# A change to a kernel

A Trainium2 kernel in Tile for eight cores. Each change is traced through the code before it is run; then its result is given, and at the end why.

## The inputs

From the reference program:

~~~python
kernel_name = 'mk_seq_preln_d1_jaxref_r8_b5619e'
_drawn_inputs = setup_float32
def setup_float32(seed: int=0):
    np.random.seed(seed)
    _w = jnp.asarray
    def _L0_attn_setup():
        import jax, jax.numpy as jnp
        import numpy as np
        NUM_HEADS = 16
        key = jax.random.key(0)
        ks = jax.random.split(key, 9)
        B, S, D = (2, 256, 256)
        scale = 1.0 / np.sqrt(D).astype(np.float32)
        x = jax.random.normal(ks[0], (B, S, D), jnp.float32)
        wq = jax.random.normal(ks[1], (D, D), jnp.float32) * scale
        wk = jax.random.normal(ks[2], (D, D), jnp.float32) * scale
        wv = jax.random.normal(ks[3], (D, D), jnp.float32) * scale
        wo = jax.random.normal(ks[4], (D, D), jnp.float32) * scale
        bq = jax.random.normal(ks[5], (D,), jnp.float32) * 0.02
        bk = jax.random.normal(ks[6], (D,), jnp.float32) * 0.02
        bv = jax.random.normal(ks[7], (D,), jnp.float32) * 0.02
        bo = jax.random.normal(ks[8], (D,), jnp.float32) * 0.02
        return {'x': x, 'wq': wq, 'bq': bq, 'wk': wk, 'bk': bk, 'wv': wv, 'bv': bv, 'wo': wo, 'bo': bo}
    _L0_attn_in = _L0_attn_setup()
    def _L0_ffn_setup():
        import jax, jax.numpy as jnp
        import numpy as np
        NUM_EXPERTS = 64
        TOP_K = 8
        HIDDEN = 256
        INTER = 128
        key = jax.random.key(0)
        k1, k2, k3, k4 = jax.random.split(key, 4)
        scale = 1.0 / np.sqrt(HIDDEN)
        hidden_states = jax.random.normal(k1, (4, 256, HIDDEN), dtype=jnp.float32)
        gate_w = jax.random.normal(k2, (NUM_EXPERTS, HIDDEN), dtype=jnp.float32) * scale
        w13 = jax.random.normal(k3, (NUM_EXPERTS, 2 * INTER, HIDDEN), dtype=jnp.float32) * scale
        w2 = jax.random.normal(k4, (NUM_EXPERTS, HIDDEN, INTER), dtype=jnp.float32) * (1.0 / np.sqrt(INTER))
        return {'hidden_states': hidden_states, 'gate_w': gate_w, 'w13': w13, 'w2': w2}
    _L0_ffn_in = _L0_ffn_setup()
    _d = {'L0_attn_x': _L0_attn_in['x'], 'L0_attn_wq': _L0_attn_in['wq'], 'L0_attn_bq': _L0_attn_in['bq'], 'L0_attn_wk': _L0_attn_in['wk'], 'L0_attn_bk': _L0_attn_in['bk'], 'L0_attn_wv': _L0_attn_in['wv'], 'L0_attn_bv': _L0_attn_in['bv'], 'L0_attn_wo': _L0_attn_in['wo'], 'L0_attn_bo': _L0_attn_in['bo'], 'L0_ffn_gate_w': _L0_ffn_in['gate_w'], 'L0_ffn_w13': _L0_ffn_in['w13'], 'L0_ffn_w2': _L0_ffn_in['w2']}
    _x0 = _d['L0_attn_x']
    _d['L0_attn_x'] = jax.random.normal(jax.random.fold_in(jax.random.key(0), 1), (8, 256, 256), dtype=_x0.dtype)
    del _x0
    return _d
def setup_float32(seed=0):
    import zlib
    import numpy as np
    out = dict(_drawn_inputs(seed))
    spreads = {}
    factors = {'L0_attn_bq': 8.0, 'L0_attn_bk': 8.0, 'L0_attn_bv': 2.694, 'L0_attn_bo': 2.777}
    for name, (base, spread) in spreads.items():
        noise = np.random.default_rng([zlib.crc32(name.encode()), seed]).standard_normal(out[name].shape)
        drawn = base * np.exp(spread * noise) if base else spread * noise
        out[name] = jnp.asarray(drawn.astype(out[name].dtype))
    for name, factor in factors.items():
        out[name] = (out[name] * factor).astype(out[name].dtype)
    return out
def setup_inputs():
    return {k: jnp.asarray(v).astype(jnp.bfloat16) for k, v in setup_float32(0).items()}
~~~

## The kernel

This version passes the check below.

~~~python
import concourse.bass as bass
import concourse.tile as tile
from concourse import mybir
from concourse.masks import make_identity
from contextlib import ExitStack
ALL = ("core_a", "core_b", "hbm")
GROUPS = [list(range(8))]
BF = mybir.dt.bfloat16
F32 = mybir.dt.float32
I32 = mybir.dt.int32
AF = mybir.ActivationFunctionType
OP = mybir.AluOpType
AX = mybir.AxisListType
ENG = {mybir.EngineType.PE, mybir.EngineType.Activation, mybir.EngineType.DVE}
CAP = 32
OVT = 32
KOV = 3
def input_shard_spec():
    return {"L0_attn_x": (ALL, None, None)}
def kernel(tc: tile.TileContext, ins: dict, outs: list) -> None:
    nc = tc.nc
    out = outs[0]
    x_d = ins["L0_attn_x"]
    w13_d = ins["L0_ffn_w13"].ap()
    w2_d = ins["L0_ffn_w2"].ap()
    with ExitStack() as es:
        one = es.enter_context(tc.sbuf_pool(name="one", bufs=1))
        work = es.enter_context(tc.sbuf_pool(name="work", bufs=2))
        hp = es.enter_context(tc.sbuf_pool(name="hp", bufs=8))
        psum = es.enter_context(tc.psum_pool(name="psum", bufs=2))
        def pb_(name, dt=F32, tag="b", bufs=6):
            return psum.tile([128, 512 if dt == F32 else 1024], dt, name=name, tag=tag, bufs=bufs)
        def pl_(name, dt=F32):
            return pb_(name, dt, "l", 2)
        def T(shape, dt, name):
            return one.tile(shape, dt, name=name)
        def vcopy(o, i):
            nc.vector.tensor_copy(o, i)
        def acopy(o, i):
            nc.scalar.copy(out=o, in_=i)
        nc.scalar.preload_act_table_set("natural_log_exp_and_others")
        x_sb = T([128, 2, 256], BF, "x_sb")
        wqk = T([128, 2, 2, 256], BF, "wqk")
        wvo = T([128, 2, 2, 256], BF, "wvo")
        brow = T([1, 4, 256], BF, "brow")
        gw = T([64, 256], BF, "gw")
        w13 = T([128, 8, 2, 256], BF, "w13")
        w2 = T([128, 8, 2, 128], BF, "w2")
        wload = lambda n: ins["L0_attn_" + n].ap().rearrange("(t p) d -> p t d", p=128)
        nc.sync.dma_start(out=x_sb[:], in_=x_d[0].rearrange("(t p) d -> p t d", p=128))
        nc.scalar.dma_start(out=wqk[:, 0], in_=wload("wq"))
        pid = nc.sync.partition_id()
        nc.scalar.dma_start(out=wqk[:, 1], in_=wload("wk"))
        for i, n in enumerate(("bq", "bk")):
            nc.scalar.dma_start(out=brow[:, i], in_=ins["L0_attn_" + n][:].unsqueeze(0))
        nc.sync.dma_start(out=wvo[:, 0], in_=wload("wv"))
        for h in range(2):
            nc.sync.dma_start(out=w13[:, 4 * h:4 * h + 4],
                              in_=w13_d[bass.ds(pid * 8 + 4 * h, 4)].rearrange("e (g p) h -> p e g h", p=128))
        nc.sync.dma_start(out=wvo[:, 1], in_=wload("wo"))
        nc.sync.dma_start(out=w2[:], in_=w2_d[bass.ds(pid * 8, 8)].rearrange("e (p t) i -> p e t i", t=2))
        eps = T([128, 1], F32, "eps")
        nc.gpsimd.memset(eps[:], 1e-5)
        ident = T([128, 128], BF, "ident")
        make_identity(nc, ident[:])
        wqkT = T([128, 2, 2, 16, 32], BF, "wqkT")
        bpad = T([1, 2, 16, 32], BF, "bpad")
        ones = T([128, 128], BF, "ones")
        nc.gpsimd.memset(ones[:], 1.0)
        wz = T([128, 512], BF, "wz")
        nc.vector.memset(wz[:], 0.0)
        nc.vector.memset(wqkT[:], 0.0)
        nc.vector.memset(bpad[:], 0.0)
        cmask = T([128, 128], BF, "cmask")
        nc.gpsimd.affine_select(out=cmask[:], in_=ones[:], compare_op=OP.is_ge, fill=0.0, base=0,
                                pattern=[[1, 128]], channel_multiplier=-1)
        vaug = T([128, 2, 16, 17], BF, "vaug")
        for i, n in ((2, "bv"), (3, "bo")):
            nc.gpsimd.dma_start(out=brow[:, i], in_=ins["L0_attn_" + n][:].unsqueeze(0))
        nc.gpsimd.dma_start(out=gw[:], in_=ins["L0_ffn_gate_w"][:, :])
        nc.gpsimd.memset(vaug[:, :, :, 16:17], 1.0)
        iota1 = T([128, 32], BF, "iota1")
        nc.gpsimd.iota(iota1[:], pattern=[[1, 32]], base=1, channel_multiplier=0, allow_small_or_imprecise_dtypes=True)
        iota4 = T([128, 32, 4], BF, "iota4")
        nc.gpsimd.iota(iota4[:], pattern=[[1, 32], [0, 4]], base=1, channel_multiplier=0, allow_small_or_imprecise_dtypes=True)
        revp = T([1, 64], F32, "revp")
        nc.gpsimd.iota(revp[:], pattern=[[1, 64]], base=1, channel_multiplier=0, allow_small_or_imprecise_dtypes=True)
        xn = T([128, 2, 256], BF, "xn")
        xnT = T([128, 2, 256], BF, "xnT")
        wvoT = T([128, 2, 2, 256], BF, "wvoT")
        bcol = T([128, 8], F32, "bcol")
        qkT = T([128, 2, 4, 256], BF, "qkT")
        pT = T([128, 16, 384], BF, "pT")
        x1 = T([128, 2, 256], F32, "x1")
        xn2 = T([128, 2, 256], BF, "xn2")
        xn2T = T([128, 2, 256], BF, "xn2T")
        gwT = T([128, 2, 64], BF, "gwT")
        w13T = T([128, 2, 8, 256], BF, "w13T")
        w2T = T([128, 8, 256], BF, "w2T")
        attn = T([128, 2, 256], BF, "attn")
        attnT = T([128, 2, 256], BF, "attnT")
        def tps(ps, srcs, width=128):
            for i, s in enumerate(srcs):
                nc.tensor.transpose(ps[: s.shape[1], width * i:width * i + s.shape[0]], s,
                                    ident[: s.shape[0], : s.shape[0]])
        def quad(src):
            return [src[:, t, 128 * k:128 * k + 128] for k in range(2) for t in range(2)]
        def transpose_act(src, dst, engs):
            for t in range(2):
                ps = pb_("tp", BF)
                tps(ps, [src[:, t, 128 * k:128 * k + 128] for k in range(2)])
                engs[t](dst[:, :, 128 * t:128 * t + 128], ps[:, 0:256].rearrange("p (k c) -> p k c", k=2))
        def heat(n):
            if n:
                heater = pb_("heater")
            for i in range(n):
                nc.tensor.matmul(heater[:], lhsT=wz[:, 0:128], rhs=wz[:], start=True, stop=True)
        def ln_bn(st, x, t):
            nc.vector.bn_stats(out=st[:, t], in_=x[:, t, :])
        def ln_new():
            return work.tile([128, 2, 6], F32, name="st", tag="st")
        def ln_stats(st, nmr=None):
            mv = work.tile([128, 2, 2], F32, name="mv", tag="mv")
            rs = work.tile([128, 2], F32, name="rs", tag="rs")
            for t in range(2):
                nc.vector.bn_aggr(out=mv[:, t], in_=st[:, t])
            if nmr is not None:
                nc.gpsimd.tensor_scalar(nmr[:], mv[:, 1, 0:1], -1.0, None, op0=OP.mult)
            nc.scalar.activation(rs[:], mv[:, :, 1], AF.Ln, bias=eps[:])
            nc.scalar.activation(rs[:], rs[:], AF.Exp, scale=-0.5)
            return mv, rs
        def ln_apply(x, o, mv, rs):
            for t in range(2):
                nc.vector.tensor_scalar(o[:, t, :], x[:, t, :], mv[:, t, 0:1], rs[:, t:t + 1], op0=OP.subtract, op1=OP.mult)
        def bias_cols():
            pb = pb_("pb")
            for i in range(8):
                nc.tensor.matmul(pb[:, i:i + 1],
                                 lhsT=bpad[:, i // 4, 4 * (i % 4):4 * (i % 4) + 4, :].rearrange("p h d -> p (h d)"),
                                 rhs=ones[0:1, 0:1], start=True, stop=True)
            vcopy(bcol[:], pb[:, 0:8])
        def proj(g):
            pq = [pl_("pq"), pl_("pk")]
            for w in range(2):
                for k in range(2):
                    nc.tensor.matmul(pq[w][:, 0:256],
                                     lhsT=wqkT[:, w, k, 4 * g:4 * g + 4, :].rearrange("p h d -> p (h d)"),
                                     rhs=xnT[:, k], start=(k == 0), stop=(k == 1))
            nc.vector.tensor_scalar(qkT[:, 0, g], pq[0][:, 0:256], bcol[:, g:g + 1], None, op0=OP.add)
            if g == 0:
                nc.scalar.activation(qkT[:, 1, g], pq[1][:, 0:256], AF.Identity, bias=bcol[:, 4 + g:5 + g])
            else:
                nc.vector.tensor_scalar(qkT[:, 1, g], pq[1][:, 0:256], bcol[:, 4 + g:5 + g], None, op0=OP.add)
        def wvo_prep(w, eng):
            ps = pb_("tpv", BF)
            tps(ps, quad(wvo[:, w]))
            eng(wvoT[:, w].rearrange("p k c -> p (k c)"), ps[:, 0:512])
        def vproj(t):
            pv = pb_("pv")
            nc.tensor.matmul(pv[:, 0:256], lhsT=ones[0:1, :], rhs=brow[:, 2], start=True, stop=False)
            for k in range(2):
                nc.tensor.matmul(pv[:, 0:256], lhsT=xnT[:, k, 128 * t:128 * t + 128], rhs=wvoT[:, 0, k], start=False, stop=(k == 1))
            vcopy(vaug[:, t, :, 0:16], pv[:, 0:256].rearrange("p (h d) -> p h d", d=16))
        w13b = [(e, g, k) for e in range(8) for k in range(2) for g in range(2)]
        def wprep_t(i):
            ps = pb_("tpw", BF)
            if i < 4:
                tps(ps, [w13[:, e, g, 128 * k:128 * k + 128] for e, g, k in w13b[8 * i:8 * i + 8]])
            elif i < 6:
                tps(ps, [w2[:, e, t] for e in range(4 * i - 16, 4 * i - 12) for t in range(2)])
            else:
                tps(ps, [gw[:, 128 * k:128 * k + 128] for k in range(2)], width=64)
            return ps
        def wprep_e(i, ps, eng):
            if i < 4:
                eng(w13T[:, :, 2 * i:2 * i + 2, :].rearrange("p k e c -> p e k c"),
                    ps[:].rearrange("p (e k c) -> p e k c", e=2, k=2))
            elif i < 6:
                eng(w2T[:, 4 * i - 16:4 * i - 12, :].rearrange("p e c -> p (e c)"), ps[:])
            else:
                eng(gwT[:].rearrange("p k c -> p (k c)"), ps[:, 0:128])
        def wprep_h(i, ps, h, eng):
            if i < 4:
                eng(w13T[:, :, 2 * i + h, :], ps[:, 512 * h:512 * h + 512].rearrange("p (k c) -> p k c", k=2))
            else:
                e = 4 * i - 16 + 2 * h
                eng(w2T[:, e:e + 2, :].rearrange("p e c -> p (e c)"), ps[:, 512 * h:512 * h + 512])
        def wprep(i, eng):
            wprep_e(i, wprep_t(i), eng)
        def scores(g, js=range(4)):
            for j in js:
                ps = pb_("sc")
                b = 32 * j
                nc.tensor.matmul(ps[:, 0:256], lhsT=qkT[b:b + 32, 1, g, 0:128], rhs=qkT[b:b + 32, 0, g, :],
                                 start=True, stop=True, tile_position=(b, 0))
                nc.tensor.matmul(ps[:, 256:384], lhsT=qkT[b:b + 32, 1, g, 128:256], rhs=qkT[b:b + 32, 0, g, 128:256],
                                 start=True, stop=True, tile_position=(b, 0))
                nc.scalar.activation(pT[:, 4 * g + j, :], ps[:, 0:384], AF.Exp, scale=0.25)
        def masks(g, eng=nc.vector):
            for h0 in (4 * g, 4 * g + 2):
                diag = pT[:, h0:h0 + 2, :].rearrange("p h (b c) -> p h b c", c=128)[:, :, 0::2, :]
                eng.tensor_mul(diag, diag, cmask[:].unsqueeze(1).unsqueeze(1).to_broadcast([128, 2, 2, 128]))
        def pvm(g, po):
            for h in range(4 * g, 4 * g + 4):
                c = 17 * h
                nc.tensor.matmul(po[0][:, c:c + 17], lhsT=pT[:, h, 0:128], rhs=vaug[:, 0, h, :], start=True, stop=True)
            for h in range(4 * g, 4 * g + 4):
                c = 17 * h
                nc.tensor.matmul(po[1][:, c:c + 17], lhsT=pT[:, h, 128:256], rhs=vaug[:, 0, h, :], start=True, stop=False)
                nc.tensor.matmul(po[1][:, c:c + 17], lhsT=pT[:, h, 256:384], rhs=vaug[:, 1, h, :], start=False, stop=True)
        rec = T([128, 2, 16], F32, "rec")
        def residual(t):
            pps = pb_("pp%d" % t)
            nc.tensor.matmul(pps[:, 0:256], lhsT=ones[0:1, :], rhs=brow[:, 3], start=True, stop=False)
            nc.tensor.matmul(pps[:, 0:256], lhsT=ident[:], rhs=x_sb[:, t], start=False, stop=False)
            return pps
        def normalize(po, t):
            pr = po[t][:, 0:272].rearrange("p (h d) -> p h d", d=17)
            nc.vector.reciprocal(rec[:, t], pr[:, :, 16])
            nc.vector.tensor_mul(attn[:, t].rearrange("p (h d) -> p h d", d=16), pr[:, :, 0:16],
                                 rec[:, t].unsqueeze(2).to_broadcast([128, 16, 16]))
        def tp2(src, dst, t, eng):
            ps = pb_("tp", BF)
            tps(ps, [src[:, t, 128 * k:128 * k + 128] for k in range(2)])
            eng(dst[:, :, 128 * t:128 * t + 128], ps[:, 0:256].rearrange("p (k c) -> p k c", k=2))
        def oproj(pps, st, t):
            o = pps[:, 0:256]
            for k in range(2):
                nc.tensor.matmul(o, lhsT=attnT[:, k, 128 * t:128 * t + 128], rhs=wvoT[:, 1, k], start=False, stop=(k == 1))
            nc.vector.bn_stats(out=st[:, t], in_=o)
        S = T([128, 2, 2, 8, 32, 4], BF, "S")
        Sc = T([128, 2, 2, 8, 32, 4], BF, "Sc")
        ST = T([128, 2, 2, 8, 128], BF, "ST")
        PC = [(t, g) for t in range(2) for g in range(2)]
        snd = {p: T([128, 8, 2, 128], BF, "snd%d%d" % p) for p in PC}
        rcv = {p: T([128, 8, 2, 16, 2, 4], BF, "rcv%d%d" % p) for p in PC}
        ret = {p: T([128, 8, 256], BF, "ret%d%d" % p) for p in PC}
        rr = {p: T([128, 8, 256], BF, "rr%d%d" % p) for p in PC}
        y = T([128, 2, 256], BF, "y")
        every = [T([128, 8, 256], BF, "every%d" % t) for t in range(2)]
        A2A = "R P S F -> S P R F"
        AG = "R P F -> S P R F"
        def spread(src, t, g):
            return src[:, t].rearrange("p (r g j) -> p g r j", g=2, j=4)[:, g].unsqueeze(2).to_broadcast([128, 8, 32, 4])
        def slots(t, g, hs=(0, 8)):
            a, b = hs
            nc.vector.tensor_tensor(S[:, t, g, a:b], spread(posm, t, g)[:, a:b],
                                    iota4[:].unsqueeze(1).to_broadcast([128, b - a, 32, 4]), op=OP.is_equal)
        def gather_mm(t, g, engs):
            for h in range(2):
                for k in range(2):
                    ps = pb_("pgx")
                    nc.tensor.matmul(ps[:], lhsT=xn2[:, t, 128 * k:128 * k + 128],
                                     rhs=S[:, t, g, 4 * h:4 * h + 4].rearrange("p r c j -> p (r c j)"), start=True, stop=True)
                    engs[2 * h + k](snd[t, g][:, 4 * h:4 * h + 4, k], ps[:].rearrange("p (r s) -> p r s", r=4))
        good = T([128, 2, 2, 16], BF, "good")
        gcnt = T([1, 1], I32, "gcnt")
        def check_mark(t):
            nc.gpsimd.tensor_scalar(good[:, 0, t], rec[:, t], 1e-30, None, op0=OP.is_ge)
            nc.gpsimd.tensor_scalar(good[:, 1, t], rec[:, t], 1e20, None, op0=OP.is_le)
        def check_sums():
            pc = pl_("pc")
            nc.tensor.matmul(pc[0:1, 0:64], lhsT=ones[:, 0:1], rhs=good[:].rearrange("p a t h -> p (a t h)"), start=True, stop=True)
            with nc.allow_low_precision("integer counts"):
                nc.vector.tensor_reduce(gcnt[:], pc[0:1, 0:64], axis=AX.X, op=OP.add)
        call = T([128, 2, 64], BF, "call")
        msk = T([128, 2, 64], BF, "msk")
        posm = T([128, 2, 64], BF, "posm")
        m8 = T([128, 2, 8], F32, "m8")
        zp = T([128, 2, 64], F32, "zp")
        ex = T([128, 2, 64], F32, "ex")
        nm = T([128, 2], F32, "nm")
        sm = T([128, 2], F32, "sm")
        rc = T([128, 2], F32, "rc")
        te = lambda ap: ap.rearrange("p t e -> p (t e)")
        def ln2(st, mv, rs, t):
            nc.vector.bn_aggr(out=mv[:, t], in_=st[:, t])
            nc.scalar.activation(rs[:, t:t + 1], mv[:, t, 1:2], AF.Ln, bias=eps[:])
            nc.scalar.activation(rs[:, t:t + 1], rs[:, t:t + 1], AF.Exp, scale=-0.5)
        def logits(t):
            p = pl_("pl")
            for k in range(2):
                nc.tensor.matmul(p[:, 0:64], lhsT=xn2T[:, k, 128 * t:128 * t + 128], rhs=gwT[:, k], start=(k == 0), stop=(k == 1))
            return p
        def top_max(p, t):
            nc.vector.max(out=m8[:, t], in_=p[:, 0:64])
        def top_rest(p, t):
            nc.vector.match_replace(out=zp[:, t], in_to_replace=m8[:, t], in_values=p[:, 0:64], imm_value=-3.0e38)
        def top_mask(p, t):
            nc.vector.tensor_tensor(msk[:, t], zp[:, t], p[:, 0:64], op=OP.not_equal)
            pp = pb_("ppos")
            nc.tensor.matmul(pp[:, 0:64], lhsT=cmask[:], rhs=msk[:, t], start=True, stop=True)
            return pp
        def place(pp, t):
            nc.vector.tensor_mul(posm[:, t], pp[:, 0:64], msk[:, t])
        def softmax(p, t):
            nc.gpsimd.tensor_scalar(nm[:, t:t + 1], m8[:, t, 0:1], -1.0, None, op0=OP.mult)
            nc.scalar.activation(ex[:, t], p[:, 0:64], AF.Exp, bias=nm[:, t:t + 1], accum_out=sm[:, t:t + 1])
            nc.gpsimd.tensor_mul(ex[:, t], ex[:, t], msk[:, t])
        warm = T([1, 1], F32, "warm")
        def weights():
            nc.vector.reciprocal(rc[:], sm[:])
            nc.vector.tensor_mul(call[:], ex[:], rc[:].unsqueeze(2).to_broadcast([128, 2, 64]))
        def tail(po, first=False):
            st = ln_new()
            mv = work.tile([128, 2, 2], F32, name="mv", tag="mv")
            rs = work.tile([128, 2], F32, name="rs", tag="rs")
            pps = [residual(0)]
            for t in range(2):
                normalize(po, t)
                if first:
                    check_mark(t)
            if first:
                wprep(6, acopy)
            tp2(attn, attnT, 0, acopy)
            if first:
                p2 = wprep_t(2)
            tp2(attn, attnT, 1, acopy)
            oproj(pps[0], st, 0)
            pps.append(residual(1))
            ln2(st, mv, rs, 0)
            oproj(pps[1], st, 1)
            if first:
                check_sums()
                wprep_h(2, p2, 0, acopy)
            ln2(st, mv, rs, 1)
            for t in range(2):
                nc.vector.tensor_scalar(xn2[:, t, :], pps[t][:, 0:256], mv[:, t, 0:1], rs[:, t:t + 1], op0=OP.subtract, op1=OP.mult)
            if first:
                heat(2)
            tp2(xn2, xn2T, 0, vcopy)
            for t in range(2):
                acopy(x1[:, t], pps[t][:, 0:256])
            if first:
                wprep_h(2, p2, 1, acopy)
        with tc.manual_schedule(engines=ENG):
            heat(7)
            pw = []
            for w in range(2):
                ps = pb_("wtp", BF)
                tps(ps, quad(wqk[:, w]))
                pw.append(ps[:, 0:512].rearrange("p (a b) -> p a b", a=4))
            def wevac(w, k, eng):
                eng(wqkT[:, w, k, :, 0:16], pw[w][:, 2 * k:2 * k + 2].rearrange("p t (h d) -> p (t h) d", d=16))
            st = ln_new()
            for t in range(2):
                ln_bn(st, x_sb, t)
            mv, rs = ln_stats(st)
            ln_apply(x_sb, xn, mv, rs)
            wevac(0, 0, acopy)
            wevac(0, 1, acopy)
            vcopy(bpad[:, :, :, 0:16], brow[:, 0:2].rearrange("p w (h d) -> p w h d", d=16))
            wevac(1, 0, vcopy)
            transpose_act(xn, xnT, [acopy, vcopy])
            wevac(1, 1, acopy)
            bias_cols()
            proj(0)
            wvo_prep(0, vcopy)
            heat(1)
            scores(0, (0, 1))
            proj(1)
            scores(0, (2, 3))
            vproj(0)
            scores(1, (0, 1))
            proj(2)
            scores(1, (2, 3))
            vproj(1)
            scores(2, (0, 1))
            proj(3)
            masks(0, nc.gpsimd)
            scores(2, (2, 3))
            masks(1, nc.gpsimd)
            wprep(0, vcopy)
            scores(3, (0, 1))
            po = [pl_("po0"), pl_("po1")]
            pvm(0, po)
            scores(3, (2, 3))
            masks(2)
            pvm(1, po)
            wvo_prep(1, acopy)
            pvm(2, po)
            masks(3)
            wprep(1, acopy)
            pvm(3, po)
            tail(po, True)
        ngood = nc.values_load(gcnt[0:1, 0:1], min_val=0, max_val=8192)
        with tc.If(ngood < 8192):
            mx = T([128, 2, 4], F32, "mx")
            mpad = T([128, 2, 128], BF, "mpad")
            nc.vector.memset(mpad[:], 0.0)
            pos = T([128, 2, 272], F32, "pos")
            with tc.For_i(0, 4, 1) as g:
                qg, kg = qkT[:, 0, bass.ds(g, 1)], qkT[:, 1, bass.ds(g, 1)]
                qs, ks = T([128, 256], BF, "qs"), T([128, 256], BF, "ks")
                vcopy(qs[:].unsqueeze(1), qg)
                vcopy(ks[:].unsqueeze(1), kg)
                for j in range(4):
                    b = 32 * j
                    for t in range(2):
                        nk = 128 * (t + 1)
                        ps = pb_("fsc")
                        sc = work.tile([128, 256], F32, name="fs", tag="fs")
                        nc.tensor.matmul(ps[:, 0:nk], lhsT=qs[b:b + 32, 128 * t:128 * t + 128], rhs=ks[b:b + 32, 0:nk],
                                         start=True, stop=True, tile_position=(b, 0))
                        vcopy(sc[:, 0:nk], ps[:, 0:nk])
                        nc.gpsimd.affine_select(out=sc[:, nk - 128:nk], in_=sc[:, nk - 128:nk], compare_op=OP.is_ge, fill=-3.0e38,
                                                base=0, pattern=[[-1, 128]], channel_multiplier=1)
                        nc.vector.tensor_reduce(mx[:, t, j:j + 1], sc[:, 0:nk], axis=AX.X, op=OP.max)
                nc.vector.tensor_scalar(mpad[:, :, 16::32], mx[:], -1.0, None, op0=OP.mult)
                ps = pb_("mtp", BF)
                tps(ps, [mpad[:, t] for t in range(2)])
                nc.vector.tensor_add(qs[:], qs[:], ps[:, 0:256])
                for j in range(4):
                    nc.gpsimd.affine_select(out=ks[32 * j:32 * j + 32], in_=ks[32 * j:32 * j + 32],
                                            compare_op=OP.not_equal, fill=1.0, base=-16, pattern=[[0, 256]], channel_multiplier=1)
                pe = T([128, 4, 384], BF, "pe")
                vg = T([128, 2, 4, 17], BF, "vg")
                vcopy(vg[:], vaug[:, :, bass.ds(g * 4, 4), :])
                pg = [pl_("pg0"), pl_("pg1")]
                for j in range(4):
                    ps = pb_("fe")
                    b, c = 32 * j, 17 * j
                    nc.tensor.matmul(ps[:, 0:256], lhsT=ks[b:b + 32, 0:128], rhs=qs[b:b + 32, :], start=True, stop=True,
                                     tile_position=(b, 0))
                    nc.tensor.matmul(ps[:, 256:384], lhsT=ks[b:b + 32, 128:256], rhs=qs[b:b + 32, 128:256],
                                     start=True, stop=True, tile_position=(b, 0))
                    nc.scalar.activation(pe[:, j], ps[:, 0:384], AF.Exp, scale=0.25)
                    for d in (0, 256):
                        nc.gpsimd.affine_select(out=pe[:, j, d:d + 128], in_=pe[:, j, d:d + 128], compare_op=OP.is_ge, fill=0.0,
                                                base=0, pattern=[[1, 128]], channel_multiplier=-1)
                    nc.tensor.matmul(pg[0][:, c:c + 17], lhsT=pe[:, j, 0:128], rhs=vg[:, 0, j], start=True, stop=True)
                    nc.tensor.matmul(pg[1][:, c:c + 17], lhsT=pe[:, j, 128:256], rhs=vg[:, 0, j], start=True, stop=False)
                    nc.tensor.matmul(pg[1][:, c:c + 17], lhsT=pe[:, j, 256:384], rhs=vg[:, 1, j], start=False, stop=True)
                for t in range(2):
                    vcopy(pos[:, t, bass.ds(g * 68, 68)], pg[t][:, 0:68])
            tail([pos[:, 0], pos[:, 1]])
        Sd = T([128, 8, 32, 4], BF, "Sd")
        om = T([128, 2, 64], BF, "om")
        cov = T([128, 2, 64], BF, "cov")
        ot = T([128, 2], BF, "ot")
        rkm = T([128, 2], BF, "rkm")
        So = T([128, 2, OVT], BF, "So")
        SoT = T([OVT, 2, 128], BF, "SoT")
        icnt = T([1, 1], I32, "icnt")
        ind = T([1, 64], F32, "ind")
        key = T([1, 64], F32, "key")
        top = T([1, 8], F32, "top")
        eid = T([1, KOV], I32, "eid")
        pick = T([1, KOV, 64], BF, "pick")
        xo = T([128, 2, OVT], BF, "xo")
        co = T([64, OVT], BF, "co")
        sel = T([64, KOV, 128], BF, "sel")
        w13o = [T([128, 2, 256], BF, "w13o%d" % k) for k in range(KOV)]
        w2o = [T([128, 2, 128], BF, "w2o%d" % k) for k in range(KOV)]
        woT = [T([128, 6, 128], BF, "woT%d" % k) for k in range(KOV)]
        oh = T([128, KOV, OVT], BF, "oh")
        orow = T([OVT, 256], BF, "orow")
        ENG2 = ENG | {mybir.EngineType.Pool}
        with tc.collective(replica_groups=GROUPS, sems=10,
                           shared_outs=[rcv[p][:] for p in PC] + [rr[p][:] for p in PC] + [e[:] for e in every]) as cc:
            def send(i, dst, src, whole=None, **kw):
                inc = cc.remote_dma_broadcast_einops(dst, src, remote_sem=cc.sems[i], **kw)
                cc.wait_inc(cc.sems[i], inc, acquire=[whole if whole is not None else dst])
            def slots_c(t, g, eng=nc.vector):
                eng.tensor_tensor(Sc[:, t, g], S[:, t, g], spread(call, t, g), op=OP.mult)
            def slots_p(t, g, a):
                sub = Sd[:, a:a + 4]
                nc.gpsimd.tensor_tensor(sub, spread(posm, t, g)[:, a:a + 4],
                                        iota4[:].unsqueeze(1).to_broadcast([128, 4, 32, 4]), op=OP.subtract)
                nc.gpsimd.tensor_scalar(S[:, t, g, a:a + 4], sub, 0.0, None, op0=OP.is_equal)
            def gather_send(t, g):
                send(2 * t + g, rcv[t, g][:].rearrange("p r k a b j -> p r (k a b j)"),
                     snd[t, g][:].rearrange("p r a b -> p r (a b)"), rearrange=A2A)
            def gather(t, g, engs):
                gather_mm(t, g, engs)
                gather_send(t, g)
            def over_mark():
                nc.vector.tensor_scalar(om[:], posm[:], float(CAP), None, op0=OP.is_gt)
                nc.vector.tensor_reduce(ot[:], om[:], axis=AX.X, op=OP.max)
                nc.vector.tensor_mul(cov[:], call[:], om[:])
            def over_rank():
                prk, pcs = pl_("prk"), pl_("pcs")
                nc.tensor.matmul(prk[:, 0:2], lhsT=cmask[:], rhs=ot[:], start=True, stop=False, skip_group_check=True)
                nc.tensor.matmul(prk[:, 1:2], lhsT=ones[:], rhs=ot[:, 0:1], start=False, stop=True, skip_group_check=True)
                nc.tensor.matmul(pcs[0:1, 0:128], lhsT=ones[:, 0:1], rhs=te(om[:]), start=True, stop=True)
                for t in range(2):
                    nc.tensor.matmul(pcs[0:1, 128:129], lhsT=ones[:, 0:1], rhs=ot[:, t:t + 1], start=(t == 0), stop=(t == 1))
                nc.vector.tensor_reduce(ind[:], pcs[0:1, 0:128].rearrange("p (t e) -> p e t", t=2), axis=AX.X, op=OP.add)
                nc.vector.tensor_mul(rkm[:], prk[:, 0:2], ot[:])
                nc.vector.scalar_tensor_tensor(key[:], ind[:], 0.0, revp[:], op0=OP.is_gt, op1=OP.mult)
                nc.vector.tensor_tensor(So[:], rkm[:].unsqueeze(2).to_broadcast([128, 2, OVT]),
                                        iota1[:, 0:OVT].unsqueeze(1).to_broadcast([128, 2, OVT]), op=OP.is_equal)
                nc.vector.max(out=top[:], in_=key[:])
                nc.vector.tensor_scalar(eid[:], top[:, 0:KOV], -1.0, 0.0, op0=OP.add, op1=OP.max)
                nc.vector.tensor_tensor(pick[:], key[:].unsqueeze(1).to_broadcast([1, KOV, 64]),
                                        top[:, 0:KOV].unsqueeze(2).to_broadcast([1, KOV, 64]), op=OP.is_equal)
                with nc.allow_low_precision("integer counts"):
                    nc.vector.scalar_tensor_tensor(icnt[:], pcs[0:1, 128:129], float(OVT), top[:, KOV:KOV + 1],
                                                   op0=OP.is_gt, op1=OP.add)
            def over_load():
                _, evs = nc.values_load_multi_w_load_instructions(eid[:], engines=[mybir.EngineType.SP], min_val=0, max_val=63)
                for k, ev in enumerate(evs):
                    nc.sync.dma_start(out=w13o[k][:], in_=w13_d[bass.ds(ev, 1)].rearrange("e (g p) h -> p (e g) h", p=128))
                    nc.sync.dma_start(out=w2o[k][:], in_=w2_d[bass.ds(ev, 1)].rearrange("e (p t) i -> p (e t) i", t=2))
            def over_gather():
                pov, psl = pl_("pov"), pl_("psl")
                for k in range(2):
                    for t in range(2):
                        nc.tensor.matmul(pov[:, OVT * k:OVT * k + OVT], lhsT=xn2[:, t, 128 * k:128 * k + 128], rhs=So[:, t],
                                         start=(t == 0), stop=(t == 1))
                for t in range(2):
                    nc.tensor.matmul(pov[0:64, 2 * OVT:3 * OVT], lhsT=cov[:, t], rhs=So[:, t], start=(t == 0), stop=(t == 1))
                for k in range(KOV):
                    nc.tensor.matmul(psl[0:64, 128 * k:128 * k + 128], lhsT=pick[0:1, k], rhs=ones[0:1, :], start=True, stop=True)
                acopy(xo[:].rearrange("p k c -> p (k c)"), pov[:, 0:2 * OVT])
                acopy(co[:], pov[0:64, 2 * OVT:3 * OVT])
                vcopy(sel[:].rearrange("p k c -> p (k c)"), psl[0:64, 0:128 * KOV])
            def over_misc():
                pst = pb_("pso", BF)
                for t in range(2):
                    nc.tensor.transpose(pst[0:OVT, 128 * t:128 * t + 128], So[:, t], ident[:])
                vcopy(SoT[:].rearrange("p t c -> p (t c)"), pst[0:OVT, 0:256])
            def over_w(k, eng):
                ps = pb_("otp", BF)
                tps(ps, [w13o[k][:, g, 128 * i:128 * i + 128] for g in range(2) for i in range(2)] + [w2o[k][:, t] for t in range(2)])
                eng(woT[k][:].rearrange("p a c -> p (a c)"), ps[:, 0:768])
            def over_up():
                pgo, puo, pcb = pl_("pgo"), pb_("puo"), pl_("pcb")
                for k in range(KOV):
                    for o, dst in ((0, pgo), (1, puo)):
                        for i in range(2):
                            nc.tensor.matmul(dst[:, OVT * k:OVT * k + OVT], lhsT=woT[k][:, 2 * o + i], rhs=xo[:, i],
                                             start=(i == 0), stop=(i == 1))
                    nc.tensor.matmul(pcb[:, OVT * k:OVT * k + OVT], lhsT=sel[:, k], rhs=co[:], start=True, stop=True)
                n = KOV * OVT
                sg = hp.tile([128, n], BF, name="sgo", tag="sgo", bufs=1)
                nc.scalar.activation(sg[:], pgo[:, 0:n], AF.Silu)
                ohf = oh[:].rearrange("p k c -> p (k c)")
                nc.vector.tensor_mul(ohf, sg[:], puo[:, 0:n])
                nc.vector.tensor_mul(ohf, ohf, pcb[:, 0:n])
            def over_down():
                poo = pl_("poo")
                for k in range(KOV):
                    nc.tensor.matmul(poo[0:OVT, 0:256], lhsT=oh[:, k], rhs=woT[k][:, 4:6].rearrange("p a c -> p (a c)"),
                                     start=(k == 0), stop=(k == KOV - 1))
                acopy(orow[:], poo[0:OVT, 0:256])
            hts = {}
            def up(t, g, js=range(4)):
                for j in js:
                    e = 4 * g + j
                    gu = pb_("gu")
                    for o in range(2):
                        for k in range(2):
                            nc.tensor.matmul(gu[:, 256 * o:256 * o + 256], lhsT=w13T[:, k, e, 128 * o:128 * o + 128],
                                             rhs=rcv[t, g][:, :, k, :, :, j].rearrange("p r a b -> p b r a"),
                                             start=(k == 0), stop=(k == 1))
                    sg = hp.tile([128, 256], BF, name="sg", tag="sg", bufs=3)
                    nc.scalar.activation(sg[:], gu[:, 0:256], AF.Silu)
                    hT = hp.tile([128, 2, 128], BF, name="hT", tag="hT")
                    nc.vector.tensor_mul(hT[:].rearrange("p b s -> p (b s)"), sg[:], gu[:, 256:512])
                    hts[t, g, j] = hT
            def down(t, g):
                for q in range(4):
                    ps = pb_("po")
                    for i in range(2):
                        b, j = q // 2, 2 * (q % 2) + i
                        nc.tensor.matmul(ps[:, 256 * i:256 * i + 256], lhsT=hts[t, g, j][:, b], rhs=w2T[:, 4 * g + j],
                                         start=True, stop=True)
                    (vcopy if q == 1 else acopy)(ret[t, g][:, 2 * q:2 * q + 2].rearrange("p a d -> p (a d)"), ps[:])
                send(4 + 2 * t + g, rr[t, g][:].rearrange_multi_partition("(c a) r d -> c a r d", a=8),
                     ret[t, g][:].rearrange_multi_partition("(s c) a d -> s c a d", s=8), whole=rr[t, g][:],
                     rearrange="R S c a d -> S c a R d")
            def stt(t, g, eng):
                ps = pb_("pst", BF)
                for r in range(8):
                    nc.tensor.transpose(ps[:, 128 * r:128 * r + 128], Sc[:, t, g, r].rearrange("p c j -> p (c j)"), ident[:])
                eng(ST[:, t, g].rearrange("p r c -> p (r c)"), ps[:])
            accs = {}
            def combine(t, g):
                if g == 0:
                    accs[t] = pl_("acc%d" % t)
                for r in range(8):
                    nc.tensor.matmul(accs[t][:, 0:256], lhsT=ST[:, t, g, r], rhs=rr[t, g][:, r],
                                     start=(g == 0 and r == 0), stop=(t == 1 and g == 1 and r == 7))
            def combine_over(t):
                nc.tensor.matmul(accs[t][:, 0:256], lhsT=SoT[:, t], rhs=orow[:], start=False, stop=(t == 0))
            def result(t):
                nc.vector.tensor_add(y[:, t].rearrange("p (c i) -> p c i", i=2),
                                     accs[t][:, 0:256].rearrange("p (i c) -> p c i", i=2),
                                     x1[:, t].rearrange("p (c i) -> p c i", i=2))
                send(8 + t, every[t][:], y[:, t], repeat=AG)
                ov = out.rearrange("r (t p) f -> p r t f", p=128)
                for q in range(2):
                    nc.sync.dma_start(out=ov[:, 4 * q:4 * q + 4, t], in_=every[t][:, 4 * q:4 * q + 4])
            with tc.manual_schedule(engines=ENG2):
                tp2(xn2, xn2T, 1, vcopy)
                p0 = logits(0)
                p1 = logits(1)
                p4 = wprep_t(4)
                top_max(p0, 0)
                wprep_h(4, p4, 0, vcopy)
                top_rest(p0, 0)
                top_max(p1, 1)
                heat(1)
                q0 = top_mask(p0, 0)
                top_rest(p1, 1)
                heat(1)
                q1 = top_mask(p1, 1)
                place(q0, 0)
                softmax(p0, 0)
                softmax(p1, 1)
                nc.scalar.activation(warm[:], sm[0:1, 0:1], AF.Silu)
                slots(0, 0, (0, 4))
                slots(0, 0, (4, 8))
                heat(1)
                gather_mm(0, 0, [vcopy, acopy, vcopy, acopy])
                gather_send(0, 0)
                slots(0, 1)
                p3 = wprep_t(3)
                wprep_h(4, p4, 1, acopy)
                place(q1, 1)
                slots_p(1, 1, 0)
                gather_mm(0, 1, [acopy, acopy, vcopy, acopy])
                gather_send(0, 1)
                slots_p(1, 1, 4)
                slots(1, 0)
                wprep_e(3, p3, vcopy)
                gather(1, 0, [acopy, vcopy, acopy, acopy])
                weights()
                up(0, 0, (0, 1))
                p5 = wprep_t(5)
                gather(1, 1, [acopy, vcopy, acopy, acopy])
                up(0, 0, (2, 3))
                wprep_e(5, p5, vcopy)
                over_mark()
                over_rank()
                over_load()
                up(0, 1, (0,))
                down(0, 0)
                slots_c(0, 0)
                up(0, 1, (1, 2, 3))
                over_gather()
                over_misc()
                up(1, 0, (0,))
                down(0, 1)
                slots_c(0, 1)
                slots_c(1, 0, nc.gpsimd)
                slots_c(1, 1, nc.gpsimd)
                stt(0, 0, vcopy)
                up(1, 0, (1, 2, 3))
                over_w(0, vcopy)
                over_w(1, acopy)
                down(1, 0)
                over_w(2, vcopy)
                stt(0, 1, vcopy)
                up(1, 1)
                over_up()
                stt(1, 0, vcopy)
                down(1, 1)
                over_down()
            nres = nc.values_load(icnt[0:1, 0:1], min_val=0, max_val=256)
            with tc.If(nres > 0):
                nc.vector.memset(SoT[:], 0.0)
                rkey = T([1, 64], F32, "rkey")
                nex = T([1, 1], F32, "nex")
                nexi = T([1, 1], I32, "nexi")
                rtop = T([1, 8], F32, "rtop")
                ei = T([1, 1], I32, "ei")
                vcopy(rkey[:], key[:])
                nc.vector.tensor_scalar(ind[:], key[:], 0.0, None, op0=OP.is_gt)
                nc.vector.tensor_reduce(nex[:], ind[:], axis=AX.X, op=OP.add)
                vcopy(nexi[:], nex[:])
                nx = nc.values_load(nexi[0:1, 0:1], min_val=0, max_val=64)
                w13e = T([128, 2, 256], BF, "w13e")
                w2e = T([128, 2, 128], BF, "w2e")
                wT = T([128, 6, 128], BF, "wT")
                ce = T([128, 2, 1], F32, "ce")
                with tc.For_i(0, nx, 1):
                    nc.vector.max(out=rtop[:], in_=rkey[:])
                    nc.vector.tensor_scalar(ei[:], rtop[:, 0:1], -1.0, None, op0=OP.add)
                    nc.vector.tensor_scalar(ind[:], rkey[:], rtop[:, 0:1], None, op0=OP.not_equal)
                    nc.vector.tensor_mul(rkey[:], rkey[:], ind[:])
                    ev = nc.values_load(ei[0:1, 0:1], min_val=0, max_val=63)
                    nc.sync.dma_start(out=w13e[:], in_=w13_d[bass.ds(ev, 1)].rearrange("e (g p) h -> p (e g) h", p=128))
                    nc.sync.dma_start(out=w2e[:], in_=w2_d[bass.ds(ev, 1)].rearrange("e (t p) i -> p (e t) i", p=128))
                    vcopy(ce[:], cov[:, :, bass.ds(ev, 1)])
                    ps = pb_("ftp", BF)
                    tps(ps, [w13e[:, g, 128 * k:128 * k + 128] for g in range(2) for k in range(2)] + [w2e[:, t] for t in range(2)])
                    vcopy(wT[:].rearrange("p a c -> p (a c)"), ps[:, 0:768])
                    gu = pb_("fgu")
                    for o in range(2):
                        for k in range(2):
                            nc.tensor.matmul(gu[:, 256 * o:256 * o + 256], lhsT=wT[:, 2 * o + k], rhs=xn2T[:, k],
                                             start=(k == 0), stop=(k == 1))
                    sg = hp.tile([128, 256], BF, name="fsg", tag="sg", bufs=3)
                    nc.scalar.activation(sg[:], gu[:, 0:256], AF.Silu)
                    h = hp.tile([128, 256], BF, name="fh", tag="hT")
                    nc.vector.tensor_mul(h[:], sg[:], gu[:, 256:512])
                    po = pb_("fpo")
                    for t in range(2):
                        nc.tensor.matmul(po[:, 256 * t:256 * t + 256], lhsT=h[:, 128 * t:128 * t + 128],
                                         rhs=wT[:, 4:6].rearrange("p a c -> p (a c)"), start=True, stop=True)
                        nc.vector.scalar_tensor_tensor(x1[:, t], po[:, 256 * t:256 * t + 256], ce[:, t], x1[:, t],
                                                       op0=OP.mult, op1=OP.add)
            with tc.manual_schedule(engines=ENG):
                combine(0, 0)
                stt(1, 1, acopy)
                combine(0, 1)
                combine_over(0)
                result(0)
                combine(1, 0)
                combine_over(1)
                combine(1, 1)
                result(1)
~~~

## The check

Each version is built for the chip and then run in the instruction-level simulator with its race detector on. The run must end, and the outputs must be finite and agree with the reference within bounds. A version can fail by a data race, a semaphore race, a deadlock, NaN or inf, wrong values, a read of memory that it has not written, or a refusal by the build. The simulator fills memory that was never written with NaN and refuses most reads of bytes that still belong to an earlier tile. Tile gives a tile its slot at its first write; tiles of one tag take their slots in the order in which the code first writes them, while other ready work may be reordered; a deadlock over slots is found when the kernel is built.

## Change 1, to the kernel above

~~~diff
--- before.py
+++ after.py
@@ -179,12 +179,15 @@
                 eng(w2T[:, 4 * i - 16:4 * i - 12, :].rearrange("p e c -> p (e c)"), ps[:])
             else:
                 eng(gwT[:].rearrange("p k c -> p (k c)"), ps[:, 0:128])
-        def wprep_h(i, ps, h, eng):
+        def half(i, h, eng):
+            ps = pb_("tph", BF)
             if i < 4:
-                eng(w13T[:, :, 2 * i + h, :], ps[:, 512 * h:512 * h + 512].rearrange("p (k c) -> p k c", k=2))
+                tps(ps, [w13[:, e, g, 128 * k:128 * k + 128] for e, g, k in w13b[8 * i + 4 * h:8 * i + 4 * h + 4]])
+                eng(w13T[:, :, 2 * i + h, :], ps[:, 0:512].rearrange("p (k c) -> p k c", k=2))
             else:
                 e = 4 * i - 16 + 2 * h
-                eng(w2T[:, e:e + 2, :].rearrange("p e c -> p (e c)"), ps[:, 512 * h:512 * h + 512])
+                tps(ps, [w2[:, a, t] for a in (e, e + 1) for t in range(2)])
+                eng(w2T[:, e:e + 2, :].rearrange("p e c -> p (e c)"), ps[:, 0:512])
         def wprep(i, eng):
             wprep_e(i, wprep_t(i), eng)
         def scores(g, js=range(4)):
@@ -246,9 +249,11 @@
             a, b = hs
             nc.vector.tensor_tensor(S[:, t, g, a:b], spread(posm, t, g)[:, a:b],
                                     iota4[:].unsqueeze(1).to_broadcast([128, b - a, 32, 4]), op=OP.is_equal)
-        def gather_mm(t, g, engs):
+        def gather_mm(t, g, engs, mid=lambda: None):
             for h in range(2):
                 for k in range(2):
+                    if h == 1 and k == 1:
+                        mid()
                     ps = pb_("pgx")
                     nc.tensor.matmul(ps[:], lhsT=xn2[:, t, 128 * k:128 * k + 128],
                                      rhs=S[:, t, g, 4 * h:4 * h + 4].rearrange("p r c j -> p (r c j)"), start=True, stop=True)
@@ -288,6 +293,7 @@
             nc.vector.match_replace(out=zp[:, t], in_to_replace=m8[:, t], in_values=p[:, 0:64], imm_value=-3.0e38)
         def top_mask(p, t):
             nc.vector.tensor_tensor(msk[:, t], zp[:, t], p[:, 0:64], op=OP.not_equal)
+        def rank_mm(t):
             pp = pb_("ppos")
             nc.tensor.matmul(pp[:, 0:64], lhsT=cmask[:], rhs=msk[:, t], start=True, stop=True)
             return pp
@@ -314,25 +320,22 @@
                 wprep(6, acopy)
             tp2(attn, attnT, 0, acopy)
             if first:
-                p2 = wprep_t(2)
+                half(2, 0, vcopy)
             tp2(attn, attnT, 1, acopy)
             oproj(pps[0], st, 0)
             pps.append(residual(1))
+            acopy(x1[:, 0], pps[0][:, 0:256])
             ln2(st, mv, rs, 0)
             oproj(pps[1], st, 1)
             if first:
                 check_sums()
-                wprep_h(2, p2, 0, acopy)
+            acopy(x1[:, 1], pps[1][:, 0:256])
             ln2(st, mv, rs, 1)
             for t in range(2):
                 nc.vector.tensor_scalar(xn2[:, t, :], pps[t][:, 0:256], mv[:, t, 0:1], rs[:, t:t + 1], op0=OP.subtract, op1=OP.mult)
             if first:
-                heat(2)
-            tp2(xn2, xn2T, 0, vcopy)
-            for t in range(2):
-                acopy(x1[:, t], pps[t][:, 0:256])
-            if first:
-                wprep_h(2, p2, 1, acopy)
+                heat(3)
+            tp2(xn2, xn2T, 0, acopy)
         with tc.manual_schedule(engines=ENG):
             heat(7)
             pw = []
@@ -593,45 +596,45 @@
                 for q in range(2):
                     nc.sync.dma_start(out=ov[:, 4 * q:4 * q + 4, t], in_=every[t][:, 4 * q:4 * q + 4])
             with tc.manual_schedule(engines=ENG2):
-                tp2(xn2, xn2T, 1, vcopy)
                 p0 = logits(0)
+                tp2(xn2, xn2T, 1, acopy)
+                top_max(p0, 0)
+                top_rest(p0, 0)
+                half(2, 1, acopy)
+                top_mask(p0, 0)
+                q0 = rank_mm(0)
                 p1 = logits(1)
-                p4 = wprep_t(4)
-                top_max(p0, 0)
-                wprep_h(4, p4, 0, vcopy)
-                top_rest(p0, 0)
+                heat(1)
                 top_max(p1, 1)
-                heat(1)
-                q0 = top_mask(p0, 0)
+                place(q0, 0)
                 top_rest(p1, 1)
-                heat(1)
-                q1 = top_mask(p1, 1)
-                place(q0, 0)
                 softmax(p0, 0)
                 softmax(p1, 1)
                 nc.scalar.activation(warm[:], sm[0:1, 0:1], AF.Silu)
                 slots(0, 0, (0, 4))
                 slots(0, 0, (4, 8))
-                heat(1)
-                gather_mm(0, 0, [vcopy, acopy, vcopy, acopy])
+                top_mask(p1, 1)
+                heat(2)
+                gather_mm(0, 0, [vcopy, acopy, acopy, vcopy], lambda: slots(0, 1))
                 gather_send(0, 0)
-                slots(0, 1)
-                p3 = wprep_t(3)
-                wprep_h(4, p4, 1, acopy)
+                q1 = rank_mm(1)
+                half(3, 0, acopy)
                 place(q1, 1)
+                slots(1, 0)
                 slots_p(1, 1, 0)
-                gather_mm(0, 1, [acopy, acopy, vcopy, acopy])
+                gather_mm(0, 1, [acopy, vcopy, acopy, acopy])
+                half(3, 1, vcopy)
+                half(4, 0, vcopy)
                 gather_send(0, 1)
                 slots_p(1, 1, 4)
-                slots(1, 0)
-                wprep_e(3, p3, vcopy)
-                gather(1, 0, [acopy, vcopy, acopy, acopy])
+                gather(1, 0, [acopy, vcopy, acopy, vcopy])
+                half(4, 1, acopy)
                 weights()
                 up(0, 0, (0, 1))
-                p5 = wprep_t(5)
+                half(5, 0, vcopy)
                 gather(1, 1, [acopy, vcopy, acopy, acopy])
                 up(0, 0, (2, 3))
-                wprep_e(5, p5, vcopy)
+                half(5, 1, vcopy)
                 over_mark()
                 over_rank()
                 over_load()
~~~

### Trace

**Step 1. The diff, hunk by hunk.**
- `wprep_h` becomes `half(i, h, eng)`. It takes its own PSUM tile "tph" (tag "b", one bank), runs four transposes, and evacuates `ps[:, 0:512]` to w13T or w2T.
- `gather_mm` gains `mid`, called before its fourth matmul group.
- `top_mask` loses its matmul. `rank_mm(t)` takes tag "b" and reads `msk[:, t]`.
- `tail`: `wprep_t(2)` becomes `half(2, 0, vcopy)`. The x1 copies move to just after each `oproj`, heat goes from 2 to 3, and xn2T half 0 is evacuated by ScalarE.
- The collective's opening is reordered: logits, `tp2(…, 1, …)`, top_*, `rank_mm`, `softmax`, `slots`, `half` for (2,1) to (5,1). Tiles p0, p1, q0, q1, msk, posm, ex, S and snd are affected.

**Step 2. `half`: are the indices right?** `w13b` is ordered e, then k, then g, so each expert takes four entries. For i=2, h=0 the slice is 16:20, expert 4. For h=1 it is 20:24, expert 5. For i=3, h=1 it is 28:32, expert 7. The destination is `w13T[:, :, 2 * i + h, :]`, experts 4, 5 and 7 in turn. The columns run k-major with g inside, 256 columns per k, which matches `"p (k c) -> p k c"` with k=2.

For i=4, h=0, e is 0 and `w2[:, a, t]` covers a=0,1, which is four blocks of 128. For i=5, h=1, e is 6, covering 6 and 7. Four BF16 blocks fill 512 of the bank's 1024 elements. Source operands are 128 by 128.

**Step 3. Is every weight block produced before use?** The calls are `wprep(0)`, `wprep(1)`, `wprep(6)` and half (2,0), (2,1), (3,0), (3,1), (4,0), (4,1), (5,0), (5,1). Together these give w13T experts 0–7, w2T 0–7 and gwT. `up(0, 0)` uses experts 0–3 from `wprep(0)` and `wprep(1)`. `up(0, 1)` uses 4–7 after `half(3, 1, vcopy)`. `down(0, 0)` uses w2T 0–3 after `half(4, 1, acopy)`, and `down(0, 1)` uses 4–7 after `half(5, 1, vcopy)`. Nothing is missing.

**Step 4. `tail`.** `acopy(x1[:, 0], pps[0][:, 0:256])` follows `oproj(pps[0], st, 0)`, whose last matmul has `stop=(k == 1)`, so the sum is complete. The copy shares the bank with DVE's `bn_stats`. Tile serialises two engines on one bank of one tensor, so no collision follows. pps[0] is still live for the xn2 `tensor_scalar`.

In the conditional second `tail`, the `first` blocks are skipped and x1, xn2 and xn2T half 0 are rewritten, as needed. `half(2, 1, acopy)` now sits in the collective and therefore runs once on either path. No loose end remains in this hunk.

**Step 5. PSUM slots.** Tag "l" has two slots. po0 and po1 hold both until `normalize`, pc takes one, then p0 and p1 follow. pc is released after its `tensor_reduce`, which comes before p1's first write. p0 lives through softmax 0. p1 lives through `top_mask(p1, 1)`, which now stands after the slots calls. The next "l" tiles are prk and pcs in `over_rank`, much later.

Tag "b" has six. Around the opening, the tiles are "tp", "tph", q0, one heater, another heater, and then four "pgx" tiles, each evacuated by ScalarE or VectorE. q0 ends at `place(q0, 0)`, ahead of the pgx tiles. q1 is allocated only after `gather_mm(0, 0, …)`. At no point are more than six held by readers that come after a blocked writer. No slot cycle appears.

**Step 6. `gather_mm` with `mid`.** `lambda: slots(0, 1)` issues two-input DVE work before the fourth pgx matmul. It writes `S[:, 0, 1]`, while the matmuls read `S[:, 0, 0]`. It reads `posm[:, 0]`, written by `place(q0, 0)`. The fourth evacuation is a `vcopy` queued behind it; it is delayed but does not wait on anything later.

**Step 7. logits and transposes.** `logits(0)` reads `xn2T[:, k, 0:128]`, written by the tail's `tp2(xn2, xn2T, 0, acopy)`. `logits(1)` reads columns 128:256 and stands after `tp2(xn2, xn2T, 1, acopy)`. Both inputs have a writer beforehand.

**Step 8. msk, by t.** For t=0 the order is `top_max(p0, 0)`, `top_rest(p0, 0)`, `top_mask(p0, 0)`, `rank_mm(0)`, `place(q0, 0)`, `softmax(p0, 0)`. `msk[:, 0]` is written before its matmul, its product and its Pool use.

For t=1 the order is `top_max(p1, 1)`, `top_rest(p1, 1)`, `softmax(p1, 1)`, the warm activation, two slots calls, and then `top_mask(p1, 1)`. What does softmax read? Its body ends with `nc.gpsimd.tensor_mul(ex[:, t], ex[:, t], msk[:, t])`. With t=1 that reads `msk[:, 1]`, 64 BF16 columns on every partition.

Who has written those bytes? The only writer of msk is the `tensor_tensor(msk[:, t], zp[:, t], …)` in `top_mask`, and for t=1 it comes later in the code. `T([128, 2, 64], BF, "msk")` is a bufs=1 tile with its own name, with no memset. The first `top_mask` fills only the t=0 half. The conditional block touches neither msk nor ex.

Could Tile turn this around? Dependencies are taken in the order instructions are traced. The Pool read comes first, so the DVE write becomes a write-after-read and waits for it. The read therefore always precedes the write. There is no race, and no cycle either: Pool waits only on ScalarE's Exp, which needs p1 and nm, both available.

**Step 9. The consequence.** `msk[:, 1]` is unwritten memory, NaN in the simulator. `ex[:, 1]` becomes NaN, `weights()` puts it into `call[:, 1]`, and `slots_c(1, 0, …)` and `slots_c(1, 1, …)` carry it into Sc, ST, `combine(1, …)` and the output rows of t=1. `over_mark` also multiplies call by om into cov. So the read comes first and NaN is its result on every core.

**Step 10. The remaining places.** `rank_mm(1)` and `place(q1, 1)` stand after `top_mask(p1, 1)`, so posm for t=1 is right. `slots(1, 0)` and `slots_p(1, 1, 0)` follow that place. The two gather sends keep their semaphore indices 0 and 1, and the matching sends 2 and 3 are unchanged in form. `half(3, 1)` and `half(4, 0)` before `gather_send(0, 1)` touch only w13T and w2T.

**Step 11. Weighing.** One fault is found, certain on every schedule: the Pool multiply in `softmax(p1, 1)` reads the t=1 half of msk before any instruction writes it. The NaN in ex, and later in the output, comes from that read. The forecast is a failure as a read of never-written memory, with NaN as the nearest alternative label.

Verdict before the run: it reads memory that it has not written, or goes out of bounds (chance of passing: 3 in 100).

### Result

The version read memory that it had not written, or went out of bounds.

~~~text
concourse.bass_interp.WorkerFailure: Worker process crashed during simulation: 1 (exit code 1), 2 (exit code 1), 3 (exit code 1), 4 (exit code 1), 5 (exit code 1), 6 (exit code 1), 7 (exit code 1), 8 (exit code 1)
Worker 1 raised RuntimeError: Attempt to read data for sbuf tensor msk_194 (id: 64) accessed memory that's uninitialized
(The other workers' errors are in this exception's `raised`, and on stderr.)
~~~

## Trying a fix

Step 8 found this fault: Worker 1's uninitialized `msk_194` (id: 64) is `msk`, read at t=1 by the Pool multiply in `softmax(p1, 1)`. The repair puts `top_mask(p1, 1)` before that call, which keeps both Exp activations ahead of the Silu one.

~~~diff
--- before.py
+++ after.py
@@ -609,4 +609,5 @@
                 place(q0, 0)
                 top_rest(p1, 1)
+                top_mask(p1, 1)
                 softmax(p0, 0)
                 softmax(p1, 1)
@@ -614,5 +615,4 @@
                 slots(0, 0, (0, 4))
                 slots(0, 0, (4, 8))
-                top_mask(p1, 1)
                 heat(2)
                 gather_mm(0, 0, [vcopy, acopy, acopy, vcopy], lambda: slots(0, 1))
~~~

`msk[:, 1]` now has its writer ahead of the Pool multiply and of `rank_mm(1)`. The moved comparison needs only `zp[:, 1]` and p1, both ready after `top_rest(p1, 1)`, so the VectorE order gains no cycle, and no tile or count is added. A second fault hidden behind the early stop, in the halved transposes, remains possible, but the recount of their writers and readers shows none. A pass is likely. Chance of passing: 92 in 100.

The patched version passed the check.

The run confirms that the moved call clears the refusal and that the rest of the change passes with it; it was not run on a chip. The patch cures the fault. It gives up the change's placing of the t=1 comparison behind both `slots(0, 0, …)` calls on VectorE. Another place to mend is the multiply in `softmax`, split off and called after `top_mask(p1, 1)`. No run tested each hunk alone.

## Why change 1 failed

The deciding rule, write before read, comes from the check's statement; the order comes from the code. Before the change, `q1 = top_mask(p1, 1)` stood ahead of both softmax calls and protected the multiply. A chip would be harmed too (not run): the multiply would take leftover SBUF bytes as the expert mask for t=1, and those weights reach the output.

The trace in hindsight. The forecast was right. Step 8 decided it, by asking who had written `msk[:, 1]` when the softmax multiply reads it, and by showing that Tile cannot reverse the two.

Step 9 is false in "NaN is its result on every core": the simulator refused the read, so no NaN was produced. Step 11 repeats this in "The NaN in ex, and later in the output". Step 9's "the output rows of t=1" is also too narrow. Were NaN let through, `cov` would carry it into `co`, whose matmul sums over both t, then into `orow` and, through `combine_over(0)`, into the t=0 rows.

The patched version keeps the `half` and `mid` edits of steps 2 and 6 and passed with them. No step rested on left-out lines.

To carry over. When a change moves the call that writes a buffer's half, list every reader of that half, including those inside helper functions whose call line does not name the buffer, and check that each still comes after the write in code order.
